# A change to a kernel

A Trainium2 kernel in raw Bass. Each change is traced through the code before it is run; then its result is given, and at the end why.

## The inputs

The reference program's inputs, by name, type and shape:

~~~text
L0_attn_a_hidden_states: float32 [16, 1024, 256]
L0_attn_a_Wq: float32 [256, 256]
L0_attn_a_Wk: float32 [256, 256]
L0_attn_a_Wv: float32 [256, 256]
L0_attn_a_Wb: float32 [256, 4]
L0_attn_a_conv_q_w: float32 [256, 4]
L0_attn_a_conv_k_w: float32 [256, 4]
L0_attn_a_conv_v_w: float32 [256, 4]
L0_attn_a_local_w: float32 [256, 7]
L0_attn_a_mid_w: float32 [256, 25]
L0_attn_a_r_w1: float32 [312, 624]
L0_attn_a_r_b1: float32 [624]
L0_attn_a_r_w2: float32 [624, 16]
L0_attn_a_r_b2: float32 [16]
L0_attn_a_mix_w: float32 [4, 64]
L0_attn_a_onorm_w: float32 [64]
L0_attn_a_Wo: float32 [256, 256]
L0_attn_b_w_qkv: float32 [768, 256]
L0_attn_b_w_out: float32 [256, 256]
L0_ffn_slot_init: float32 [64, 256]
L0_ffn_slot_scale: float32 [64, 1]
L0_ffn_w1: float32 [128, 512]
L0_ffn_b1: float32 [128]
L0_ffn_w2: float32 [64, 128]
L0_ffn_b2: float32 [64]
L0_ffn_gru_wih: float32 [768, 256]
L0_ffn_gru_whh: float32 [768, 256]
L0_ffn_gru_bih: float32 [768]
L0_ffn_gru_bhh: float32 [768]
L0_ffn_wv: float32 [256, 256]
L0_ffn_bv: float32 [256]
L0_ffn_wo: float32 [256, 256]
L0_ffn_bo: float32 [256]
L0_ffn_tau: float32 [1]
~~~

## The kernel

This version passes the check below. Parts that the changes do not touch are left out, as marked.

~~~python
from collections import namedtuple
from contextlib import ExitStack
import numpy as np
import concourse.bass as bass
from concourse import mybir
ALU = mybir.AluOpType
ACT = mybir.ActivationFunctionType
AX = mybir.AxisListType
F32 = mybir.dt.float32
BF16 = mybir.dt.bfloat16
P = 128
SEQS, L, D = 16, 1024, 256
T = L // P
HALVES = D // P
BANK = 512
NB = L // BANK
H, DH = 4, 64
MID, LOCAL = 25, 7
SHIFTS, CG = 4, 32
# ... lines 20 to 29 left out
SLOTS, FH, TOPK = 64, 128, 8
AH, AD = 16, 16
NCOMB = 6
QROWS = NCOMB * AD + 3
NEG = -1.0e30
CHUNK = 32
BLOCKS = P // CHUNK
# ... lines 37 to 52 left out
def clear(nc, s):
    nums = sorted(x.num for x in s)
    first = nums[0]
    for here, after in zip(nums, nums[1:] + [None]):
        if after != here + 1:
            nc.sync.sem_clear(range(first, here + 1))
            first = after
def setup(nc, w, k, ps, s, ones_rows):
    with ExitStack() as tmp:
        def sb(name, shape, dt=F32):
            return tmp.enter_context(nc.sbuf_tensor(name, shape, dt))
# ... lines 64 to 86 left out
        with nc.Block() as block:
            @block.sync
            def _(sp):
# ... lines 90 to 122 left out
                for dst, src in loads:
                    dst = dst if isinstance(dst, bass.AP) else dst[:]
# ... lines 125 to 217 left out
        last = nc.vector.bn_stats(k.stats[:, t, :], x[:, t, :])
    settle(last)
    for t in (2 * u, 2 * u + 1):
        last = nc.vector.bn_aggr(k.mv[:, t, :], k.stats[:, t, :])
# ... lines 222 to 224 left out
def inverse_deviations(nc, k, s, pool):
    for u in range(T // 2):
        pair = slice(2 * u, 2 * u + 2)
        pool.wait_ge(s.var, 2 * (u + 1))
        nc.gpsimd.tensor_tensor(k.rstd[:, pair], k.vare[:, pair], k.mhalf[:, 0:2], ALU.pow).then_inc(s.rstd, 1)
        pool.wait_ge(s.rstd, 2 * u + 1)
        nc.gpsimd.tensor_tensor(k.shift[:, pair], k.rstd[:, pair], k.negm[:, pair], ALU.mult).then_inc(s.rstd, 1)
def normalise_tile(nc, k, x, t):
    return nc.scalar.activation(k.xn[:, t, 0:D], x[:, t, :], ACT.Identity, bias=k.shift[:, t:t + 1],
                                scale=k.rstd[:, t:t + 1])
# ... lines 235 to 240 left out
def add_with_statistics(nc, k, s, dve, settle, out, base=None):
# ... lines 242 to 246 left out
def keep_warm(nc, k, scratch, n):
    for _ in range(n):
        nc.tensor.matmul(scratch, k.identb[:, 0:P], k.identb[:], start=True, stop=True)
# ... lines 250 to 262 left out
def next_tokens(k):
    return k.qT[:].rearrange("p a l -> p (a l)").rearrange("p (t d) -> p t d", t=T)
def next_statistics(nc, k, s, settle, u):
    pair = slice(2 * u, 2 * u + 2)
    for t in (2 * u, 2 * u + 1):
        last = nc.vector.bn_stats(k.next_stats[:, t, :], k.x0[:, t, :])
    settle(last)
    for t in (2 * u, 2 * u + 1):
        last = nc.vector.bn_aggr(k.next_mv[:, t, :], k.next_stats[:, t, :])
    settle(last)
    nc.vector.tensor_scalar(k.next_negm[:, pair], k.next_mv[:, pair, 0], -1.0, None, ALU.mult).then_inc(s.next_var, 1)
    nc.vector.tensor_scalar(k.next_vare[:, pair], k.next_mv[:, pair, 1], EPS, None, ALU.add).then_inc(s.next_var, 1)
def next_deviations(nc, k, s, pool):
    for u in range(T // 2):
        pair = slice(2 * u, 2 * u + 2)
        pool.wait_ge(s.next_var, 2 * (u + 1))
        nc.gpsimd.tensor_tensor(k.next_rstd[:, pair], k.next_vare[:, pair], k.mhalf[:, 0:2], ALU.pow).then_inc(s.next_rstd, 1)
# ... lines 280 to 290 stand in the diff
def turn_next_pe(nc, k, ps, s, n):
    for a in range(HALVES):
        for i in range(BANK // P):
            last = nc.tensor.transpose(ps[:, NEXT[n][a], i * P:(i + 1) * P],
                                       next_tokens(k)[:, n * (BANK // P) + i, a * P:(a + 1) * P], k.ident[:])
        last.then_inc(s.next_turned, 1)
def turn_next_act(nc, k, ps, s, act, n):
    for a in range(HALVES):
        act.wait_ge(s.next_turned, HALVES * n + a + 1)
        nc.scalar.activation(k.xnT[:, a, n * BANK:(n + 1) * BANK], ps[:, NEXT[n][a], :], ACT.Copy).then_inc(s.next_kept, 1)
def project_key_pe(nc, k, ps, s, pe, u):
    a, n = KEYS[u]
    pe.wait_ge(s.next_kept, HALVES * (n + 1))
    for c in range(HALVES):
        last = nc.tensor.matmul(ps[:, KEY_BANKS[u], :], k.wk[:, c, a * P:(a + 1) * P], k.xnT[:, c, n * BANK:(n + 1) * BANK],
                                start=(c == 0), stop=(c == HALVES - 1))
    last.then_inc(s.key_ps, 1)
def keep_key_act(nc, k, ps, s, act, u):
    a, n = KEYS[u]
    act.wait_ge(s.key_ps, u + 1)
    nc.scalar.activation(k.pre[:, 0, a, 3 + n * BANK:3 + (n + 1) * BANK], ps[:, KEY_BANKS[u], :], ACT.Copy).then_inc(s.key_kept, 1)
def key_tap_act(nc, k, s, act, a):
    act.wait_ge(s.padded, 1)
# ... lines 314 to 324 stand in the diff
                keep_key_act(nc, k, ps, s, act, u)
            for a in range(HALVES):
                key_tap_act(nc, k, s, act, a)
        @block.vector
        def _(dve):
# ... lines 330 to 351 stand in the diff
    def two_squares(flat):
        both = flat.rearrange("p (s i j) -> p s i j", i=CHUNK, j=CHUNK)
        return both[:, 0], both[:, 1]
    return (*two_squares(TT.rearrange("p t n -> p (t n)")[:, 0:2 * CHUNK * CHUNK]),
            *two_squares(m.local_tm.rearrange("p t d -> p (t d)")))
def substitute(nc, dve, settle, tensors, columns):
    block_a, product, X, _ = tensors
    for j in columns:
        rows, solved = slice(j + 1, CHUNK), slice(0, j + 1)
        shape = [P, CHUNK - 1 - j, j + 1]
        settle(nc.vector.tensor_tensor(product[:, rows, solved], X[:, j:j + 1, solved].to_broadcast(shape),
                                       block_a[:, rows, j:j + 1].to_broadcast(shape), ALU.mult))
        last = nc.vector.tensor_tensor(X[:, rows, solved], X[:, rows, solved], product[:, rows, solved], ALU.add)
# ... lines 365 to 371 stand in the diff
    accs = [channel_major(m.k_tm[:]), channel_major(m.v_tm), channel_major(m.mid_tm)]
    BEHIND = 2 * (3 + L) + 2
    sq = [channel_major(m.local_tm),
          pre[:].rearrange("p i a l -> p (i a l)")[:, BEHIND:BEHIND + HALVES * L].rearrange("p (a l) -> p a l", a=HALVES)]
    rows_of = [k.x1[:, 0:2, :].rearrange("p t d -> p (t d)"), m.mid_tm[:, 0:2, :].rearrange("p t d -> p (t d)")]
# ... lines 377 to 383 stand in the diff
    tensors = substitution_tensors(m, TT)
    block_a, product, X, XT = tensors
# ... lines 386 to 397 left out
    with nc.Block() as block:
        @block.gpsimd
        def _(pool):
            nc.gpsimd.memset(rep[:, :, 0:PAD + SHIFTS - 1], 0.0).then_inc(s.padded, 1)
            pool.wait_ge(s.rows_ps, 1)
            nc.gpsimd.memset(X, 0.0).then_inc(s.unit, 1)
            pool.wait_ge(s.unit, 1)
            nc.gpsimd.memset(X.rearrange("p i j -> p (i j)")[:, 0:CHUNK * CHUNK:CHUNK + 1], 1.0).then_inc(s.unit, 1)
            pool.wait_ge(s.ss, 1)
            nc.gpsimd.tensor_tensor(m.rn[:, 0, :], m.ss[:, 0, :], k.mhalf[:, 0:T * H], ALU.pow).then_inc(lc.rnorm, 1)
            pool.wait_ge(s.turned, T)
            pool.wait_ge(s.rep0, 16 * SHIFTS * (P // CG))
            pool.wait_ge(s.rep1, 16 * SHIFTS * (P // CG))
            nc.gpsimd.memset(Xd[:], 0.0).then_inc(lc.zeroed, 1)
            pool.wait_ge(s.rows_ps, 2)
            nc.gpsimd.memset(TT[:, scratch:], 0.0).then_inc(lc.zeroed, 1)
            pool.wait_ge(s.ss, 2)
            nc.gpsimd.tensor_tensor(m.rn[:, 1, :], m.ss[:, 1, :], k.mhalf[:, 0:T * H], ALU.pow).then_inc(lc.rnorm, 1)
            pool.wait_ge(lc.inverse, 1)
            nc.gpsimd.memset(TT[:, 0:scratch], 0.0).then_inc(lc.zeroed, 1)
        @block.sync
        def _(sp):
            def copies(a, shifts):
                sp.wait_ge(s.silu, HALVES + a + 1)
                for sh in shifts:
                    for g in range(P // CG):
                        sp.dma_start(rep[CG * sh:CG * (sh + 1), a * (P // CG) + g, PAD + sh:PAD + L],
                                     vT[CG * g:CG * (g + 1), a, 0:L - sh]).then_inc((s.rep0, s.rep1)[a], 16)
            sp.wait_ge(s.padded, 1)
            copies(0, range(SHIFTS))
            sp.wait_ge(s.a, T)
            for b in range(BLOCKS):
# ... lines 430 to 440 stand in the diff
            sp.dma_start(bounce[2].rearrange("b g r c -> (b g) r c"), XT).then_inc(lc.turned_out, 16)
            sp.wait_ge(lc.inverse_out, 16)
            sp.wait_ge(lc.zeroed, 1)
# ... lines 444 to 456 stand in the diff
                for n in range(NB):
                    u = ((i - 1) * HALVES + a) * NB + n
                    if u >= 4:
                        pe.wait_ge(s.pre, u - 3)
                    for c in range(HALVES):
                        last = nc.tensor.matmul(ps[:, u % 4, :], w[:, c, a * P:(a + 1) * P],
                                                k.xnT[:, c, n * BANK:(n + 1) * BANK],
                                                start=(c == 0), stop=(c == HALVES - 1))
                    last.then_inc(s.proj, 1)
            def betas():
                for n in range(NB):
                    for a in range(HALVES):
                        nc.tensor.matmul(ps[rows(2 * n + a), ROWS[0], :], k.wb[:, a, :],
                                         k.xnT[:, a, n * BANK:(n + 1) * BANK], start=True, stop=False, skip_group_check=True)
            def sums_of_squares(i):
                pe.wait_ge(s.squared, HALVES * (i + 1))
                for n in range(NB):
                    for a in range(HALVES):
                        last = nc.tensor.matmul(ps[rows(2 * n + a), ROWS[i], :], k.ones2[:],
# ... lines 476 to 484 left out
            def to_token_major(i):
# ... lines 486 to 498 stand in the diff
                for j in range(2):
                    t = 2 * u + j
                    for h in range(H):
# ... lines 502 to 504 left out
                        last = nc.tensor.matmul(ps[:, GRAM[u] + h % 2, col:col + P], kt, kt,
                                                start=(j == 0 and h < 2), stop=True, skip_group_check=True)
                last.then_inc(s.gram, 1)
            def turn_path(c, some):
                for v in some:
                    pe.wait_ge(*((lc.tm, v + 1) if c else (s.tm, T)))
# ... lines 511 to 513 left out
                                                       out_cm(aa, (2 * v + j) * P, P), k.ident[:])
                    last.then_inc(lc.turned, 1)
# ... lines 516 to 539 stand in the diff
                    pe.wait_ge((s.rep0, s.rep1)[a], 16 * SHIFTS * (P // CG))
                if u >= 4:
                    pe.wait_ge(lc.evac, u - 3)
                for j in range(steps):
                    for g in range(P // CG):
                        gg = a * (P // CG) + g
                        last = nc.tensor.matmul(
                            ps[CG * g:CG * (g + 1), 4 + u % 4, :], k.stack[:, (base + j) * GROUPS + gg, :],
                            rep[:, gg, PAD + n * BANK - SHIFTS * j:PAD + (n + 1) * BANK - SHIFTS * j],
                            start=(j == 0), stop=(j == steps - 1))
                last.then_inc(lc.conv, 1)
                if u == 1:
                    pe.wait_ge(s.tm, T)
# ... lines 553 to 555 left out
                if u == 4:
                    pe.wait_ge(lc.evac, 4)
                    pe.wait_ge(s.ss, 2)
                    turn_path(0, range(T // 2))
                if u == 6:
                    pe.wait_ge(lc.evac, 6)
                    turn_path(1, range(T // 4))
            pe.wait_ge(lc.evac, 8)
            turn_path(1, range(T // 4, T // 2))
# ... lines 565 to 572 stand in the diff
                        act.wait_ge(s.conv, a + 1)
                    nc.scalar.activation(pre[:, i % 2, a, 3 + n * BANK:3 + (n + 1) * BANK], ps[:, u % 4, :],
                                         ACT.Copy).then_inc(s.pre, 1)
            def first_tap(i, a):
                act.wait_ge(s.pre, ((i - 1) * HALVES + a + 1) * NB)
                nc.scalar.activation(accs[i][:, a, :], pre[:, i % 2, a, 0:L], ACT.Copy,
                                     scale=k.cw[:, TAPS[i], a, 0:1]).then_inc(s.tap, 1)
            def silu(i, a):
                act.wait_ge(s.conv, HALVES * i + a + 1)
                nc.scalar.activation(outs[i][:, a, :], accs[i][:, a, :], ACT.Silu).then_inc(s.silu, 1)
            def square(i, a):
                act.wait_ge(s.silu, HALVES * 2 * i + a + 1)
                nc.scalar.activation(sq[i][:, a, :], outs[2 * i][:, a, :], ACT.Square).then_inc(s.squared, 1)
            def keep_rows(i):
                act.wait_ge(s.rows_ps, i + 1)
                nc.scalar.activation(rows_of[i], ps[:, ROWS[i], :], ACT.Copy).then_inc(s.rows, 1)
# ... lines 589 to 595 stand in the diff
                act.wait_ge(lc.conv, u + 1)
                nc.scalar.activation(out_cm(a, n * BANK, BANK), ps[:, 4 + u % 4, :].rearrange("p (r d) -> p r d", d=D),
                                     ACT.Copy).then_inc(lc.evac, 1)
            def keep_path(c, dst, some):
                for v in some:
# ... lines 601 to 616 stand in the diff
            first_tap(2, 0)
            evacuate(2, 1)
            first_tap(2, 1)
            to_token_major(0, m.k_tm[:])
            to_token_major(1, m.v_tm)
            silu(2, 0)
            act.wait_ge(s.tm, T)
            nc.scalar.activation(m.ev[:], m.v_tm, ACT.Square).then_inc(lc.square, 1)
            silu(2, 1)
            for a in range(HALVES):
                square(1, a)
            keep_unit(0)
            keep_unit(1)
            keep_rows(1)
            keep_unit(2)
            keep_unit(3)
            keep_path(0, m.mid_tm, range(T // 2))
            keep_unit(4)
# ... lines 635 to 647 stand in the diff
            def convolve(i):
                tap, acc = TAPS[i], accs[i]
                for a in range(HALVES):
                    if i:
                        dve.wait_ge(s.tap, HALVES * (i - 1) + a + 1)
                    src = pre[:, i % 2, a, :]
                    for j in range(1, 4):
# ... lines 655 to 658 left out
                        else:
                            ins.then_inc(s.conv, 1)
# ... lines 661 to 666 left out
            dve.wait_ge(s.tanh, 1)
# ... lines 668 to 678 left out
            def feature_sums(i, path):
                dve.wait_ge(lc.square, i + 1)
                nc.vector.tensor_reduce(early[:, :, 3 - i, :], m.ev[:].rearrange("p t (h d) -> p t h d", h=H), AX.X, ALU.add)\
                    .then_inc(lc.summed, 1)
                nc.vector.tensor_reduce(early[:, :, 1 - i, :], path.rearrange("p t (h d) -> p t h d", h=H), AX.X, ALU.add)
            feature_sums(0, m.v_tm)
            dve.wait_ge(s.unit, 2)
            dve.wait_ge(lc.blocks, 16)
            settle(substitute(nc, dve, settle, tensors, range(CHUNK // 2)))
# ... lines 688 to 695 stand in the diff
            settle(nc.vector.tensor_tensor(m.e[:], m.rn[:, 0, :], m.beta[:], ALU.mult))
            nc.vector.tensor_tensor(m.ev[:].rearrange("p t (h d) -> p (t h) d", h=H),
                                    m.v_tm[:].rearrange("p t (h d) -> p (t h) d", h=H), bc(m.e[:], DH), ALU.mult)
    clear(nc, io)
    clear(nc, s)
    clear(nc, lc)
LAGS = (0, 1, 1, 1, 1, 2)
def delta_rule(nc, k, m, A, TT, ps, s):
    Xd = m.delta_tm[:].rearrange("p t (h n) -> p (t h) n", n=2 * CHUNK)
    C, HALF = CHUNK, 2 * CHUNK
    B0, B1, B2, B3 = (slice(C * b, C * (b + 1)) for b in range(BLOCKS))
    TOP, LOW = slice(0, HALF), slice(HALF, P)
    KSU, O, ST, KQ, AT_T, L5, L6 = 0, 1, 2, (3, 4), 5, 6, 7
    with ExitStack() as tmp:
        def sb(name, shape):
            return tmp.enter_context(nc.sbuf_tensor(name, shape, F32))
# ... lines 712 to 715 left out
        S = sb("dr_s", [P, HALVES, P])
# ... lines 717 to 721 left out
        def bank(b, n, first=0):
# ... lines 723 to 732 left out
        with nc.Block() as block:
            @block.gpsimd
            def _(pool):
                nc.gpsimd.memset(AT5[:], 0.0).then_inc(s.zeroed, 1)
                nc.gpsimd.memset(Z[:], 0.0).then_inc(s.zeroed, 1)
                nc.gpsimd.memset(S[:], 0.0).then_inc(s.zeroed, 1)
                for t0, _, _, _, _, t in steps:
                    if t0 < T:
                        if t0 >= 2:
                            pool.wait_ge(s.summed, t0 - 1)
                        for n, (i, j) in enumerate(((0, 1), (0, 2), (1, 2))):
                            nc.gpsimd.tensor_tensor(squares[:, t0 % 2, 1 + n, :], paths[i][:, t0, :], paths[j][:, t0, :],
                                                    ALU.mult).then_inc(s.products, 1)
                    if t >= 0:
                        pool.wait_ge(s.o_out, t + 1)
                        if t >= 2:
                            pool.wait_ge(s.d_summed, t - 1)
                        for n in range(3):
                            nc.gpsimd.tensor_tensor(with_delta[:, t % 2, 1 + n, :], m.delta_tm[:, t, :], paths[n][:, t, :],
                                                    ALU.mult).then_inc(s.d_products, 1)
            @block.tensor
            def _(pe):
# ... lines 755 to 758 left out
                for t0, t1, t2, t3, t4, t in steps:
# ... lines 760 to 777 left out
                    if t0 < T:
                        if t4 > 0:
                            pe.wait_ge(s.t6, t4)
                        elif t0 > 0:
                            pe.wait_ge(s.at6, t0)
                        for h in range(H):
                            last = nc.tensor.transpose(at[:, h], tile(A, t0)[:, h], k.ident[:])
                        last.then_inc(s.at_ps, 1)
                    if t >= 0:
                        if t:
                            pe.wait_ge(s.o_out, t)
                        for a in range(HALVES):
                            nc.tensor.matmul(ps[:, O, a * P:(a + 1) * P], m.qT[:, a, t * P:(t + 1) * P], S[:, a, :],
                                             start=(a == 0), stop=False, skip_group_check=True)
# ... lines 792 to 797 stand in the diff
                        if t2 > 0:
                            pe.wait_ge(s.x10, t2)
                            pe.wait_ge(s.t01, t2)
                            pe.wait_ge(s.t23, t2)
                        for h in range(H):
                            last = nc.tensor.matmul(y5[:, h], AT5[:, t1 % 2, h, :], Xd[:, t1 * H + h, 0:C],
                                                    start=(h == 0), stop=True, skip_group_check=True)
                        last.then_inc(s.y5_ps, 1)
# ... lines 806 to 815 left out
                    if 0 <= t2 < T:
                        pe.wait_ge(s.z, 2 * min(t1 + 1, T))
# ... lines 818 to 842 left out
                    if 0 <= t3 < T:
# ... lines 844 to 846 left out
                        pe.wait_ge(s.at6, t3 + 1)
# ... lines 848 to 853 left out
                    if 0 <= t4 < T:
# ... lines 855 to 858 left out
                        pe.wait_ge(s.at6, min(t0 + 1, T))
# ... lines 860 to 965 left out
def route(nc, k, m, ps, s):
    with ExitStack() as tmp:
        def sb(name, shape):
            return tmp.enter_context(nc.sbuf_tensor(name, shape, F32))
# ... lines 970 to 978 left out
        with nc.Block() as block:
            @block.scalar
            def _(act):
# ... lines 982 to 984 left out
                for n in range(NB):
                    for c in range(HC):
# ... lines 987 to 989 left out
                        nc.scalar.activation(h1T[0:rows, c, n * BANK:(n + 1) * BANK], ps[0:rows, 2 + u % 4, :], ACT.Silu,
                                             bias=k.rb1[0:rows, c:c + 1]).then_inc(s.h1, 1)
# ... lines 992 to 1069 left out
def mix_and_project(nc, k, m, ps, s):
    with ExitStack() as tmp:
        def sb(name, shape):
            return tmp.enter_context(nc.sbuf_tensor(name, shape, F32))
# ... lines 1074 to 1077 left out
        scale = sb("mi_scale", [P, T * H])
# ... lines 1079 to 1086 left out
        with nc.Block() as block:
# ... lines 1088 to 1115 left out
            def _(act):
                for n in range(NB):
                    for a in range(HALVES):
                        act.wait_ge(s.mixed, HALVES * n + a + 1)
                        nc.scalar.activation(sqT[:, a, half(n)], ps[:, HALVES * n + a, :], ACT.Square,
                                             scale=k.mixc[:, a:a + 1]).then_inc(s.square, 1)
# ... lines 1122 to 1128 left out
            def _(pe):
# ... lines 1130 to 1158 left out
                def project(n):
                    pe.wait_ge(s.ot, HALVES * (n + 1))
                    for t in range(n * TN, (n + 1) * TN):
                        for a in range(HALVES):
                            last = nc.tensor.matmul(ps[:, 4 + t // 2, (t % 2) * D:(t % 2 + 1) * D], oT[:, a, t * P:(t + 1) * P],
                                                    k.wo[:, a, :], start=(t % 2 == 0 and a == 0), stop=(a == HALVES - 1),
                                                    skip_group_check=True)
                        if t % 2:
                            last.then_inc(s.out, 1)
# ... lines 1168 to 1180 left out
def slot_ffn(nc, k, ps, s, tag, io, store=None, load=None):
    with ExitStack() as tmp:
        def sb(name, shape):
            return tmp.enter_context(nc.sbuf_tensor(name, shape, F32))
# ... lines 1185 to 1201 left out
        values = sb(f"{tag}_values", [SLOTS, D])
        with nc.Block() as block:
            @block.tensor
            def _(pe):
# ... lines 1206 to 1268 left out
                last.then_inc(s.values_ps, 1)
                pe.wait_ge(s.values, 1)
# ... lines 1271 to 1283 left out
            def _(act):
                for n in range(NB):
                    act.wait_ge(s.h_ps, n + 1)
                    nc.scalar.activation(hT[:, n * BANK:(n + 1) * BANK], ps[:, n, :], ACT.Gelu,
                                         bias=k.hbias[:, 0:1]).then_inc(s.h, 1)
# ... lines 1289 to 1297 left out
                for n in range(NB):
                    act.wait_ge(s.at_ps, n + 1)
                    nc.scalar.activation(alphaT[:, n * BANK:(n + 1) * BANK], ps[0:SLOTS, 4 + n, :],
                                         ACT.Copy).then_inc(s.alphat, 1)
                act.wait_ge(s.rz_in, 1)
                nc.scalar.activation(rz[:], rz[:], ACT.Tanh, scale=0.5).then_inc(s.rz, 1)
                act.wait_ge(s.n_in, 1)
                nc.scalar.activation(new[:], new[:], ACT.Tanh).then_inc(s.n, 1)
                if store is not None:
# ... lines 1307 to 1309 left out
                if store is None:
                    normalise_and_turn(nc, k, ps, s, act, 4)
# ... lines 1312 to 1317 stand in the diff
                settle(last)
                nc.vector.tensor_tensor(alpha[:], lg[:], top[:, :, 0:1].to_broadcast([P, T, SLOTS]),
# ... lines 1320 to 1326 left out
                settle(nc.vector.tensor_reduce(total[:], alpha[:], AX.X, ALU.add))
# ... lines 1328 to 1330 left out
                nc.vector.tensor_reduce(alpha_sum[:], alpha[:].rearrange("p t n -> p n t"), AX.X, ALU.add)\
                    .then_inc(s.alpha_sum, 1)
                dve.wait_ge(s.gathered, 1)
                nc.vector.tensor_copy(giT[:].rearrange("p a n -> p (a n)"), ps[:, 6, 0:HALVES * SLOTS]).then_inc(s.git, 1)
# ... lines 1335 to 1340 stand in the diff
                dve.wait_ge(s.gates, 2)
                settle(nc.vector.scalar_tensor_tensor(gates_n[:], ps[0:SLOTS, 1, 0:D], wsum[:, 0:1], k.bihn[:], ALU.mult,
# ... lines 1343 to 1346 left out
                settle(nc.vector.tensor_scalar(fresh[:], rz[:, D:2 * D], -0.5, 0.5, ALU.mult, ALU.add))
                settle(nc.vector.scalar_tensor_tensor(carried[:], rz[:, D:2 * D], 1.0, k.hs[:], ALU.add, ALU.mult))
# ... lines 1349 to 1358 stand in the diff
                        turned_dve(nc, k, ps, s, dve, 4, n)
                else:
                    for u in range(T // 2):
                        dve.wait_ge(s.out, u + 1)
                        xs = k.x1[:, 2 * u:2 * u + 2, :].rearrange("p t d -> p (t d)")
                        nc.vector.tensor_tensor(xs, xs, ps[:, u, :], ALU.add).then_inc(s.x_out, 1)
# ... lines 1365 to 1370 stand in the diff
            @block.sync
            def _(sp):
                if store is None:
                    sp.dma_start(k.x0[:], load).then_inc(io.loaded, 16)
                else:
                    for n in range(NB):
                        half = slice(n * (T // NB), (n + 1) * (T // NB))
                        sp.wait_ge(s.x_out, (n + 1) * (T // 2 // NB))
                        sp.dma_start(store[:, half], k.x1[:, half]).then_inc(io.stored, 16)
    clear(nc, s)
GH = 4
AG = AH // GH
NBUF = 3
# ... lines 1384 to 1388 left out
RATIO = float(AD) ** -0.5
# ... lines 1390 to 1422 left out
def slot_use_of_max(op):
# ... lines 1424 to 1430 stand in the diff
        qs = sb("sa_qs", [P, NBUF, GH, L], BF16)
# ... lines 1432 to 1441 left out
        pt = k.pre[:].rearrange("p i a l -> p (i a l)")[:, 0:2 * GH * BANK].rearrange("p (b j l) -> p b j l", b=2, j=GH)
# ... lines 1443 to 1466 left out
        def max_pe(pe, first, end):
            for n in range(first, end):
                g, op = n // NOPS, MAX_OPS[n % NOPS]
                if g == 0 and n in (0, FIRST_HALF_OPS):
                    pe.wait_ge((stacked[0], s.stacked_late)[n // FIRST_HALF_OPS], 16 * 2 * NCOMB)
                if g and n % NOPS == 0:
                    pe.wait_ge(stacked[g], 16 * 2 * NCOMB)
# ... lines 1474 to 1566 left out
        def exp_act(act, gs):
# ... lines 1568 to 1571 left out
            for j in range(GH):
                act.wait_ge(s.scores, gs * GH + j + 1)
                nc.scalar.activation(pt[:, gs % 2, j, off:BANK], ring_bank(ring_use(gs, j))[:, off:], ACT.Exp,
                                     scale=RATIO).then_inc(s.ring_out, 1)
        def mask_pool(pool, gs):
# ... lines 1577 to 1579 left out
            nc.gpsimd.affine_select(block, block, [[0, GH], [1, P]], ALU.is_ge, 0.0, base=0,
                                    channel_multiplier=-1).then_inc(s.masked, 1)
        def sums_pe(pe, gs):
            g, (n, kt) = gs // NSTEPS, STEPS[gs % NSTEPS]
            off = max(0, kt * P - n * BANK)
            if kt == 0 and g * NB + n:
                pe.wait_ge(s.o_out, g * NB + n)
            if on_diagonal(gs):
                pe.wait_ge(s.masked, sum(on_diagonal(g) for g in range(gs + 1)))
# ... lines 1589 to 1594 left out
            last.then_inc(s.sums, 1)
        def sums_dve(dve, h):
            dve.wait_ge(s.sums, end_step(h) + 1)
            if h:
                dve.wait_ge(s.osb_turned, h)
            nc.vector.tensor_copy(osb[:], ps[:, SUM_BANK, :]).then_inc(s.o_out, 1)
        def turn_sums_pe(pe, h):
            pe.wait_ge(s.o_out, h + 1)
# ... lines 1603 to 1606 left out
        def turn_sums_dve(dve, settle, h):
            g, n = h // NB, h % NB
            bank = give(dve)[:, 0, :].rearrange("p (i j c) -> p i j c", i=BANK // P, j=GH)
            dve.sem_inc(s.osb_turned, 1)
# ... lines 1611 to 1636 left out
        with nc.Block() as block:
            @block.gpsimd
            def _(pool):
                settle = chain_of(pool, s.pool)
                nc.gpsimd.memset(va[:, :, :, AD:AD + 1], 1.0).then_inc(s.const, 1)
                for u in range(2 * HALVES * NB):
                    i, a, n = unit(u)
                    cols = slice(n * BANK, (n + 1) * BANK)
# ... lines 1645 to 1651 stand in the diff
                        split_max_pool(pool, settle, TURNS[gs + 1])
                    if on_diagonal(gs):
# ... lines 1654 to 1656 left out
            def _(pe):
# ... lines 1658 to 1711 left out
                last.then_inc(s.turned, 1)
                pe.wait_ge(s.ot1, 1)
# ... lines 1714 to 1718 left out
                keep_warm(nc, k, ps[:, SUM_BANK, :], 10)
                turn_pe(nc, k, ps, s, pe, RING_BANK, 1)
            @block.scalar
            def _(act):
# ... lines 1723 to 1728 stand in the diff
                        nc.scalar.activation(part(u, 0), ps[:, u % 4, :], ACT.Copy).then_inc(s.first, 1)
# ... lines 1730 to 1741 stand in the diff
                        turn_max_act(act, TURNS[gs])
                    exp_act(act, gs)
                act.wait_ge(s.turned, 1)
                nc.scalar.activation(oT[:, 1, BANK:L], ps[:, RING_BANK, :], ACT.Copy).then_inc(s.ot1, 1)
                normalise_and_turn(nc, k, ps, s, act, RING_BANK)
            @block.vector
            def _(dve):
                settle = chain_of(dve, s.dve)
                for u in range(2 * HALVES * NB):
                    i, a, n = unit(u)
# ... lines 1752 to 1760 stand in the diff
                    if gs - 1 in HALVES_DONE:
                        sums_dve(dve, HALVES_DONE[gs - 1])
# ... lines 1763 to 1785 left out
            def _(sp):
                def stack(g, which, cols, done):
                    a, low = g // 2, (g % 2) * GH * AD
                    sp.wait_ge((s.first, s.second, s.third)[which], done)
                    for dst, src, order in ((qs, parts[0], Q_PARTS), (ks, parts[1], K_PARTS)):
                        for c in range(NCOMB):
                            if order[c] == which:
                                sp.dma_start(dst[AD * c:AD * (c + 1), g % NBUF, :, cols],
                                             src[low:low + GH * AD, which, a, cols])\
                                    .then_inc(s.stacked_late if cols.start else stacked[g], 16)
# ... lines 1796 to 1805 left out
                sp.dma_start(ks[NCOMB * AD:QROWS], ones_rows).then_inc(s.ones, 16)
# ... lines 1807 to 1820 left out
        clear(nc, stacked)
        clear(nc, s)
COMMON = "dve var rstd xn_normed xn_turned"
SET_OF = {"su": 1, "pc": 2, "dr": 1, "ro": 0, "mi": 1, "ff": 0, "sa": 1}
LENT_BY = {"ro": "pc"}
SETUP_SEMS = "loaded all_in const prepared hs pe back kept mix_square"
# ... lines 1827 to 1841 stand in the diff
        def sf(name, shape):
            return first.enter_context(nc.sbuf_tensor(name, shape, F32))
        paths = sf("paths", [P, PATHS, T, D])
        m = named(
            "DeltaTensors",
            kT=sf("kT", [P, HALVES, L]), qT=k.qT,
            paths=paths, local_tm=paths[:, 0], mid_tm=paths[:, 1], v_tm=paths[:, 2], delta_tm=paths[:, 3],
# ... lines 1849 to 1853 left out
        with ExitStack() as inner:
            pre = k.pre
# ... lines 1856 to 1867 stand in the diff
        def sb(name, shape, dt=F32):
            return ctx.enter_context(nc.sbuf_tensor(name, shape, dt))
        ps = ctx.enter_context(nc.psum_tensor("ps", [P, 8, BANK], F32))
        k = named(
            "Constants",
            wq=sb("wq", [P, HALVES, D]), wk=sb("wk", [P, HALVES, D]), wv=sb("wv", [P, HALVES, D]),
# ... lines 1874 to 1886 left out
            mhalf=sb("mhalf", [P, 2 * T * H]),
            pre=sb("pre", [P, 2, HALVES, 3 + L]), k_tm=sb("k_tm", [P, T, D]), qT=sb("qT", [P, HALVES, L]),
            next_stats=sb("next_stats", [P, T, 6]), next_mv=sb("next_mv", [P, T, 2]), next_vare=sb("next_vare", [P, T]),
            next_negm=sb("next_negm", [P, T]), next_shift=sb("next_shift", [P, T]), next_rstd=sb("next_rstd", [P, T]),
            x0=sb("x0", [P, T, D]), x1=sb("x1", [P, T, D]), xn=sb("xn", [P, T, D + 1]), xnT=sb("xnT", [P, HALVES, L]),
# ... lines 1892 to 1894 left out
        ones_rows = nc.dram_tensor("ones_rows", [QROWS - NCOMB * AD, NBUF, GH, L], BF16, kind="Internal").ap()
        with ExitStack() as early:
            setup(nc, w, k, ps, sems(nc, early, "su", SETUP_SEMS, common[SET_OF["su"]]), ones_rows)
# ... lines 1898 to 1900 left out
        stacked = [ctx.enter_context(nc.semaphore(f"sa_stacked{g}")) for g in range(AG)]
        next_x_view = w["x"].rearrange("b (t p) d -> b p t d", p=P)
        y_view = y.rearrange("b (t p) d -> b p t d", p=P)
        bounce = nc.dram_tensor("bounce", [3, BLOCKS, T * H, CHUNK, CHUNK], F32, kind="Internal").ap()
        with nc.Block() as block:
            @block.sync
# ... lines 1907 to 1913 stand in the diff
            @block.sync
            def _(sp):
                sp.wait_ge(s["io"].loaded, 16)
                sp.wait_ge(s["io"].stored, 16 * NB)
def laid_out(inputs):
    def a(name):
        return np.asarray(inputs[name])
    def lags(w, taps, steps):
        padded = np.zeros((D, SHIFTS * steps), w.dtype)
        padded[:, :taps] = w[:, ::-1]
        return padded.reshape(GROUPS, CG, steps, SHIFTS).transpose(3, 1, 2, 0).reshape(P, steps * GROUPS)
# ... lines 1925 to 1970 left out
~~~

## The check

Each version is built for the chip and then run in the instruction-level simulator with its race detector on. The run must end, and the outputs must be finite and agree with the reference within bounds. A version can fail by a data race, a semaphore race, a deadlock, NaN or inf, wrong values, a read of memory that it has not written, or a refusal by the build. The simulator fills memory that was never written with NaN and refuses most reads of bytes that still belong to an earlier tile.

## Change 1, to the kernel above

~~~diff
--- before.py
+++ after.py
@@ -280,11 +280,9 @@
         pool.wait_ge(s.next_rstd, 2 * u + 1)
         nc.gpsimd.tensor_tensor(k.next_shift[:, pair], k.next_rstd[:, pair], k.next_negm[:, pair],
                                 ALU.mult).then_inc(s.next_rstd, 1)
-def next_normalise(nc, k, s, act):
-    for t in range(T):
-        act.wait_ge(s.next_rstd, 2 * (t // 2 + 1))
-        nc.scalar.activation(next_tokens(k)[:, t, :], k.x0[:, t, :], ACT.Identity, bias=k.next_shift[:, t:t + 1],
-                             scale=k.next_rstd[:, t:t + 1]).then_inc(s.next_normed, 1)
+def next_normalise_tile(nc, k, t):
+    return nc.scalar.activation(next_tokens(k)[:, t, :], k.x0[:, t, :], ACT.Identity, bias=k.next_shift[:, t:t + 1],
+                                scale=k.next_rstd[:, t:t + 1])
 KEYS = [(a, n) for n in range(NB) for a in range(HALVES)]
 KEY_BANKS = (0, 1, 4, 5)
 NEXT = ((4, 5), (6, 7))
@@ -314,11 +312,13 @@
     act.wait_ge(s.key_kept, HALVES + a + 1)
     acc = k.k_tm[:].rearrange("p t d -> p (t d)").rearrange("p (a l) -> p a l", a=HALVES)
     nc.scalar.activation(acc[:, a, :], k.pre[:, 0, a, 0:L], ACT.Copy, scale=k.cw[:, 1, a, 0:1])
-def first_norm(nc, k, ps, sa, s, io):
+def first_norm(nc, k, ps, s, io):
     with nc.Block() as block:
         @block.scalar
         def _(act):
-            next_normalise(nc, k, sa, act)
+            for t in range(T):
+                act.wait_ge(s.next_rstd, 2 * (t // 2 + 1))
+                next_normalise_tile(nc, k, t).then_inc(s.next_normed, 1)
             for n in range(NB):
                 turn_next_act(nc, k, ps, s, act, n)
             for u in range(len(KEYS)):
@@ -330,22 +330,21 @@
             settle = chain_of(dve, s.dve)
             dve.wait_ge(io.loaded, 16)
             for u in range(T // 2):
-                next_statistics(nc, k, sa, settle, u)
+                next_statistics(nc, k, s, settle, u)
         @block.gpsimd
         def _(pool):
             nc.gpsimd.memset(k.pre[:, :, :, 0:3], 0.0).then_inc(s.padded, 1)
-            next_deviations(nc, k, sa, pool)
+            next_deviations(nc, k, s, pool)
         @block.tensor
         def _(pe):
             for n in range(NB):
-                pe.wait_ge(sa.next_normed, (n + 1) * (BANK // P))
+                pe.wait_ge(s.next_normed, (n + 1) * (BANK // P))
                 turn_next_pe(nc, k, ps, s, n)
             for u in range(len(KEYS)):
                 if u >= HALVES:
                     pe.wait_ge(s.next_kept, HALVES * NB)
                 project_key_pe(nc, k, ps, s, pe, u)
     clear(nc, s)
-    clear(nc, sa)
 def early_features(m):
     return m.prob[:].rearrange("p n c -> p (n c)").rearrange("p (t f h) -> p t f h", t=T, h=H)
 def substitution_tensors(m, TT):
@@ -365,7 +364,7 @@
         if j < columns[-1]:
             settle(last)
     return last
-def project_and_convolve(nc, k, m, rep, pre, A, TT, bounce, ps, s, lc, io):
+def project_and_convolve(nc, k, m, rep, pre, A, TT, bounce, ps, s, lc, io, inverse_in):
     def channel_major(ap):
         return ap.rearrange("p t d -> p (t d)").rearrange("p (a l) -> p a l", a=HALVES)
     vT = channel_major(m.delta_tm)
@@ -377,7 +376,8 @@
     outs = [m.kT, vT, m.qT]
     ROWS, PICKED = (7, 0), (6, 1)
     TAPS = (1, 2, 0)
-    GRAM = (4, 0, 2, 4)
+    GRAM = (4, 2, 0, 4)
+    TURN = (0, 1, 6, 7)
     NT = BANK // P
     PICKS = (4 * H, 2 * H)
     Xd = m.delta_tm
@@ -430,11 +430,11 @@
                 part = slice(CHUNK * b, CHUNK * (b + 1))
                 sp.dma_start(bounce[0, b].rearrange("g r c -> r g c"),
                              by_blocks(A, P)[part, :, part]).then_inc(s.blocks_out, 16)
-            copies(1, range(SHIFTS // 2))
+            copies(1, range(1))
             sp.wait_ge(s.blocks_out, 16 * BLOCKS)
             sp.wait_ge(s.conv, 3 * HALVES)
             sp.dma_start(block_a, bounce[0].rearrange("b g r c -> (b g) r c")).then_inc(lc.blocks, 16)
-            copies(1, range(SHIFTS // 2, SHIFTS))
+            copies(1, range(1, SHIFTS))
             sp.wait_ge(lc.inverse, 1)
             sp.dma_start(bounce[1].rearrange("b g r c -> (b g) r c"), X).then_inc(lc.inverse_out, 16)
             sp.wait_ge(lc.inverse, 2)
@@ -444,13 +444,12 @@
             for b in range(BLOCKS - 1):
                 left = CHUNK * (b % 2)
                 sp.dma_start(by_blocks(Xd, 2 * CHUNK)[rows(b), :, left:left + CHUNK],
-                             bounce[1, b].rearrange("g r c -> r g c")).then_inc(lc.inverse_in, 16)
+                             bounce[1, b].rearrange("g r c -> r g c")).then_inc(inverse_in, 16)
             sp.wait_ge(lc.turned_out, 16)
             sp.wait_ge(lc.zeroed, 3)
             for b in range(BLOCKS):
                 sp.dma_start(by_blocks(TT, P)[rows(b), :, rows(b)],
-                             bounce[2, b].rearrange("g r c -> r g c")).then_inc(lc.inverse_in, 16)
-            sp.wait_ge(lc.inverse_in, 16 * (2 * BLOCKS - 1))
+                             bounce[2, b].rearrange("g r c -> r g c")).then_inc(inverse_in, 16)
         @block.tensor
         def _(pe):
             def project(i, w, a):
@@ -486,13 +485,13 @@
                 pe.wait_ge(s.silu, HALVES * (i + 1))
                 for u in range(T // 2):
                     if i == 0:
-                        pe.wait_ge(s.a, (4, 4, 6, 6)[u])
-                        pe.wait_ge(s.pre, 2 * HALVES * NB)
+                        pe.wait_ge(s.a, 6)
+                        pe.wait_ge(s.tanh, 1)
                     else:
                         pe.wait_ge(s.tm, u + 1)
                     for j in range(2):
                         for a in range(HALVES):
-                            last = nc.tensor.transpose(ps[:, u, j * D + a * P:j * D + (a + 1) * P],
+                            last = nc.tensor.transpose(ps[:, TURN[u], j * D + a * P:j * D + (a + 1) * P],
                                                        outs[i][:, a, (2 * u + j) * P:(2 * u + j + 1) * P], k.ident[:])
                     last.then_inc(s.turned, 1)
             def gram(u):
@@ -516,24 +515,24 @@
             for a in range(HALVES):
                 project(1, k.wv, a)
             betas()
-            for a in range(HALVES):
-                project(2, k.wq, a)
+            project(2, k.wq, 0)
             sums_of_squares(0)
             pe.wait_ge(s.silu, HALVES)
             gram(0)
             pick(0)
-            pe.wait_ge(s.pre, 6)
+            pe.wait_ge(s.pre, HALVES * NB)
             gram(1)
-            pe.wait_ge(s.pre, 2 * HALVES * NB)
+            pe.wait_ge(s.pre, HALVES * NB + NB)
             gram(2)
-            keep_warm(nc, k, ps[:, ROWS[0], :], 3)
             pe.wait_ge(s.a, 2)
             gram(3)
+            pe.wait_ge(s.a, 4)
+            project(2, k.wq, 1)
             for i in range(2):
                 to_token_major(i)
-            keep_warm(nc, k, ps[:, ROWS[0], :], 4)
+            pe.wait_ge(s.a, T)
+            keep_warm(nc, k, ps[:, 4, :], 4)
             pe.wait_ge(s.padded, 1)
-            pe.wait_ge(s.a, T)
             for u, (c, a, n) in enumerate(units):
                 steps, base = ((MID_STEPS, 0), (LOCAL_STEPS, MID_STEPS))[c]
                 if u in (0, NB):
@@ -565,8 +564,8 @@
             keep_warm(nc, k, ps[:, 4, :], 8)
         @block.scalar
         def _(act):
-            def evacuate(i, a):
-                for n in range(NB):
+            def evacuate(i, a, some=range(NB)):
+                for n in some:
                     u = ((i - 1) * HALVES + a) * NB + n
                     act.wait_ge(s.proj, u + 1)
                     if i == 2:
@@ -589,7 +588,7 @@
             def to_token_major(i, dst):
                 for u in range(T // 2):
                     act.wait_ge(s.turned, i * (T // 2) + u + 1)
-                    nc.scalar.activation(dst[:, 2 * u:2 * u + 2, :].rearrange("p t d -> p (t d)"), ps[:, u, :],
+                    nc.scalar.activation(dst[:, 2 * u:2 * u + 2, :].rearrange("p t d -> p (t d)"), ps[:, TURN[u], :],
                                          ACT.Copy).then_inc(s.tm, 1)
             def keep_unit(u):
                 a, n = units[u][1:]
@@ -601,16 +600,20 @@
                     act.wait_ge(lc.turned, c * (T // 2) + v + 1)
                     nc.scalar.activation(dst[:, 2 * v:2 * v + 2, :].rearrange("p t d -> p (t d)"),
                                          ps[:, v, :], ACT.Copy).then_inc(lc.tm, 1)
-            for a in range(HALVES):
-                evacuate(1, a)
-                first_tap(1, a)
-                silu(0, a)
-            silu(1, 0)
+            nc.scalar.activation(m.e[:, 0:1], k.mhalf[:, 0:1], ACT.Silu)
+            evacuate(1, 0, range(1))
+            silu(0, 0)
+            evacuate(1, 0, range(1, NB))
+            first_tap(1, 0)
+            silu(0, 1)
+            evacuate(1, 1)
+            first_tap(1, 1)
             for a in range(HALVES):
                 square(0, a)
-            silu(1, 1)
+            silu(1, 0)
             act.wait_ge(io.stored, 16 * NB)
             keep_rows(0)
+            silu(1, 1)
             evacuate(2, 0)
             act.wait_ge(s.ss, 1)
             nc.scalar.activation(by_halves(m.beta[:]), picked(0, 1), ACT.Tanh, scale=0.5).then_inc(s.tanh, 1)
@@ -635,13 +638,13 @@
             act.wait_ge(lc.summed, 1)
             act.wait_ge(lc.tm, T // 2)
             nc.scalar.activation(m.ev[:], m.mid_tm, ACT.Square).then_inc(lc.square, 1)
-            keep_unit(5)
-            keep_unit(6)
+            act.wait_ge(lc.inverse, 1)
+            nc.scalar.activation(XT, X.rearrange("p i j -> p j i"), ACT.Copy).then_inc(lc.inverse, 1)
+            for u in range(5, 8):
+                keep_unit(u)
             act.wait_ge(lc.inverse_out, 16)
             act.wait_ge(lc.turned_out, 16)
-            keep_path(1, m.local_tm, range(T // 4))
-            keep_unit(7)
-            keep_path(1, m.local_tm, range(T // 4, T // 2))
+            keep_path(1, m.local_tm, range(T // 2))
         @block.vector
         def _(dve):
             settle = chain_of(dve, s.dve)
@@ -688,8 +691,6 @@
             dve.wait_ge(s.picked, 2)
             nc.vector.tensor_scalar(by_halves(m.ss[:, 1, :]), picked(1, 0), 1e-12, None, ALU.add).then_inc(s.ss, 1)
             substitute(nc, dve, settle, tensors, range(CHUNK // 2, CHUNK - 1)).then_inc(lc.inverse, 1)
-            dve.wait_ge(lc.inverse, 1)
-            nc.vector.tensor_copy(XT, X.rearrange("p i j -> p j i")).then_inc(lc.inverse, 1)
             feature_sums(1, m.mid_tm)
             dve.wait_ge(lc.summed, 2)
             dve.wait_ge(lc.rnorm, 1)
@@ -792,6 +793,8 @@
                     if 0 <= t1 < T:
                         if t == -1:
                             keep_warm(nc, k, ps[:, O, :], 4)
+                        if t1 == 0:
+                            pe.wait_ge(s.inverse_in, 16 * (2 * BLOCKS - 1))
                         pe.wait_ge(s.at5, 2 * (t1 + 1))
                         if t1:
                             pe.wait_ge(s.z, 2 * t1)
@@ -1312,6 +1315,10 @@
             @block.vector
             def _(dve):
                 settle = chain_of(dve, s.dve)
+                def statistics_of_next(u):
+                    if store is None:
+                        dve.wait_ge(io.loaded, 16)
+                        next_statistics(nc, k, s, settle, u)
                 dve.wait_ge(s.logits, 1)
                 for t in range(T):
                     last = nc.vector.max(top[:, t, :], lg[:, t, :])
@@ -1335,6 +1342,7 @@
                 dve.wait_ge(s.weighed, 1)
                 settle(nc.vector.tensor_scalar(wsum[:], ps[0:SLOTS, 3, 0:1], 1e-8, None, ALU.add))
                 settle(nc.vector.reciprocal(wsum[:], wsum[:]))
+                statistics_of_next(0)
                 dve.wait_ge(s.gates, 1)
                 nc.vector.scalar_tensor_tensor(rz[:], ps[0:SLOTS, 0, :], wsum[:, 0:1], k.grz[:], ALU.mult,
                                                ALU.add).then_inc(s.rz_in, 1)
@@ -1349,10 +1357,13 @@
                 dve.wait_ge(s.n, 1)
                 settle(nc.vector.tensor_tensor(mem[:], new[:], fresh[:], ALU.mult))
                 nc.vector.tensor_tensor(mem[:], mem[:], carried[:], ALU.add).then_inc(s.mem, 1)
+                statistics_of_next(1)
                 dve.wait_ge(s.memt_ps, 1)
                 nc.vector.tensor_copy(memT[:].rearrange("p a n -> p (a n)"), ps[:, 6, 0:HALVES * SLOTS]).then_inc(s.memt, 1)
+                statistics_of_next(2)
                 dve.wait_ge(s.values_ps, 1)
                 nc.vector.tensor_tensor(values[:], ps[0:SLOTS, 7, 0:D], k.bvo[:], ALU.add).then_inc(s.values, 1)
+                statistics_of_next(3)
                 if store is None:
                     add_with_statistics(nc, k, s, dve, settle, lambda u: ps[:, u, :])
                     for n in range(NB):
@@ -1365,6 +1376,7 @@
             @block.gpsimd
             def _(pool):
                 if store is None:
+                    next_deviations(nc, k, s, pool)
                     inverse_deviations(nc, k, s, pool)
                 else:
                     nc.gpsimd.memset(k.pre[:, :, :, 0:3], 0.0).then_inc(s.padded, 1)
@@ -1424,7 +1436,7 @@
     gs = next(gs for gs in range(AG * NSTEPS) if max_ops_before(gs + 1) > op)
     return slot_uses_before(gs) + op - max_ops_before(gs) if op >= max_ops_before(0) else op
 OUT_STEP = end_step(AG * NB - 2) + 3
-def softmax_attention(nc, k, ps, s, stacked, ones_rows, io):
+def softmax_attention(nc, k, ps, s, stacked, ones_rows):
     with ExitStack() as tmp:
         def sb(name, shape, dt=F32):
             return tmp.enter_context(nc.sbuf_tensor(name, shape, dt))
@@ -1645,7 +1657,6 @@
                     pool.wait_ge(s.second, u + 1)
                     nc.gpsimd.tensor_tensor(parts[i][:, 2, a, cols], rest[:, u, :], parts[i][:, 1, a, cols],
                                             ALU.subtract).then_inc(s.third, 1)
-                next_deviations(nc, k, s, pool)
                 split_max_pool(pool, settle, 0)
                 for gs in range(AG * NSTEPS):
                     if gs + 1 in TURNS:
@@ -1723,6 +1734,8 @@
                 def part(u, which):
                     i, a, n = unit(u)
                     return parts[i][:, which, a, n * BANK:(n + 1) * BANK]
+                for t in range(T // 2):
+                    next_normalise_tile(nc, k, t)
                 for u in range(2 * HALVES * NB + 1):
                     if u < 2 * HALVES * NB:
                         act.wait_ge(s.qk_ps, u + 1)
@@ -1730,12 +1743,13 @@
                     if u:
                         act.wait_ge(s.rest, u)
                         nc.scalar.activation(part(u - 1, 1), rest[:, u - 1, :], ACT.Copy).then_inc(s.second, 1)
+                for t in range(T // 2, T):
+                    next_normalise_tile(nc, k, t)
                 for u in range(T // 2):
                     act.wait_ge(s.v_ps, u + 1)
                     nc.scalar.activation(va[:, 2 * u:2 * u + 2, :, 0:AD],
                                          ps[:, 4 + u, :].rearrange("p (t h d) -> p t h d", t=2, h=AH),
                                          ACT.Copy).then_inc(s.v_out, 1)
-                next_normalise(nc, k, s, act)
                 act.wait_ge(s.third, 2 * HALVES * NB)
                 for gs in range(AG * NSTEPS):
                     if gs in TURNS:
@@ -1752,9 +1766,6 @@
                     dve.wait_ge(s.first, u + 1)
                     nc.vector.tensor_tensor(rest[:, u, :], ps[:, u % 4, :],
                                             parts[i][:, 0, a, n * BANK:(n + 1) * BANK], ALU.subtract).then_inc(s.rest, 1)
-                    if u % 2:
-                        dve.wait_ge(io.loaded, 16)
-                        next_statistics(nc, k, s, settle, u // 2)
                 max_dve(dve, 0, max_ops_before(0))
                 for gs in range(AG * NSTEPS):
                     max_dve(dve, max_ops_before(gs), max_ops_before(gs + 1))
@@ -1827,15 +1838,15 @@
 SEMS = {
     "io": "loaded stored",
     "pc": "padded proj pre tap conv silu squared rows_ps rows picked tanh ss gram a turned tm blocks_out unit rep0 rep1",
-    "lc": "blocks square summed conv evac turned tm zeroed rnorm inverse inverse_out turned_out inverse_in",
-    "dr": "zeroed products square summed d_products d_square d_summed at_ps at5 at6 y5_ps z "
+    "lc": "blocks square summed conv evac turned tm zeroed rnorm inverse inverse_out turned_out",
+    "dr": "inverse_in zeroed products square summed d_products d_square d_summed at_ps at5 at6 y5_ps z "
           "x_ps x10 t01 t23 y6_ps y6 t_ps t6 kq attn ks r u_ps u s_ps state o o_out",
     "ro": "feats ft_ps ft h1_ps h1 partial_ps partial logits shifted exp",
     "mi": "part mixed square kept summed scale_in scale wide spread ot out",
     "ff": "h_ps h logits shifted exp alpha gathered alpha_sum weighed at_ps alphat git gates rz_in rz n_in n mem memt_ps memt "
-          "values_ps values out x_out next_turned next_kept padded key_ps key_kept",
+          "values_ps values out x_out next_var next_rstd next_normed next_turned next_kept padded key_ps key_kept",
     "sa": "const ones first second third rest qk_ps v_ps v_out slot_ready slot_free merged split m_turned m_rows0 m_rows1 scores ring_out "
-          "sums o_out osb_turned pool masked stacked_late out turned ot1 next_var next_rstd next_normed",
+          "sums o_out osb_turned pool masked stacked_late out turned ot1",
 }
 def sequence(nc, k, ps, s, stacked, bounce, ones_rows, store, load):
     with ExitStack() as first:
@@ -1856,12 +1867,12 @@
             TT = pre[:].rearrange("p i a l -> p (i a l)")[:, 0:T * H * P].rearrange("p (t n) -> p t n", t=T)
             A = inner.enter_context(nc.sbuf_tensor("A", [P, T, H * P], F32))
             with nc.sbuf_tensor("rep", [P, GROUPS, PAD + L], F32) as rep:
-                project_and_convolve(nc, k, m, rep, pre, A, TT, bounce, ps, s["pc"], s["lc"], s["io"])
+                project_and_convolve(nc, k, m, rep, pre, A, TT, bounce, ps, s["pc"], s["lc"], s["io"], s["dr"].inverse_in)
             delta_rule(nc, k, m, A, TT, ps, s["dr"])
         route(nc, k, m, ps, s["ro"])
         mix_and_project(nc, k, m, ps, s["mi"])
     slot_ffn(nc, k, ps, s["ff"], "ffa", s["io"], load=load)
-    softmax_attention(nc, k, ps, s["sa"], stacked, ones_rows, s["io"])
+    softmax_attention(nc, k, ps, s["sa"], stacked, ones_rows)
     slot_ffn(nc, k, ps, s["ff"], "ffb", s["io"], store=store)
 def build(nc, w, y):
     with ExitStack() as ctx:
@@ -1907,7 +1918,7 @@
             def _(sp):
                 sp.dma_start(k.x0[:], next_x_view[SEQS - 1]).then_inc(s["io"].loaded, 16)
                 sp.sem_inc(s["io"].stored, 16 * NB)
-        first_norm(nc, k, ps, s["sa"], s["ff"], s["io"])
+        first_norm(nc, k, ps, s["ff"], s["io"])
         with nc.Fori(0, SEQS) as b:
             sequence(nc, k, ps, s, stacked, bounce, ones_rows, y_view[b], next_x_view[b])
         with nc.Block() as block:
~~~

### Trace

1. The diff in order.
- `next_normalise` becomes `next_normalise_tile`, which has no wait and no increment.
- `first_norm` uses the "ff" set for next_var, next_rstd and next_normed, and drops `clear(nc, sa)`.
- `project_and_convolve`: GRAM becomes (4, 2, 0, 4) and TURN (0, 1, 6, 7). The copies are split 1 + 3. `inverse_in` comes from the dr set, and its final wait on SP goes.
- PE: `project(2, k.wq, 1)` moves behind gram(3). Waits and warm banks change.
- ACT: a Silu into `m.e[:, 0:1]` is added, silu, evacuate and square are reordered, the XT copy comes from DVE, and keep_unit(7) comes earlier.
- `delta_rule`: PE waits `s.inverse_in` for 16 * 7 = 112 at t1 == 0.
- `slot_ffn`: next statistics on DVE and next deviations on Pool. Both leave `softmax_attention`, where the eight normalise tiles move earlier.
- SEMS moves three names from sa to ff and one from lc to dr, so the sum of names is the same.

2. PSUM banks of the projections. `project` uses bank u % 4. i=1 gives u=0..3 in banks 0..3; project(2,0) gives u=4,5 in banks 0,1 after `s.pre` 1 and 2. gram(1) now writes banks 2,3. Are u=2,3 evacuated? `pe.wait_ge(s.pre, HALVES * NB)` is 4, so yes. gram(2) writes banks 0,1 after `s.pre` 6, which covers u=4,5. gram(3) writes 4,5 after `s.a` 2, the drain of gram(0). project(2,1) writes 2,3 after `s.a` 4, the drain of gram(1). The DVE drain lines are left out; the counts fit two increments per gram in order.

3. Token-major banks. For i=0, TURN[0], TURN[1] are banks 0,1 and need gram(2) drained: `pe.wait_ge(s.a, 6)`. TURN[2] is bank 6 = PICKED[0], read by DVE for ss and by ACT for `m.beta`. ACT waits `s.ss` 1 before the tanh, and PE waits `s.tanh` 1, so both readers are done. TURN[3] is bank 7 = ROWS[0], read by keep_rows(0), which precedes the tanh on ACT's FIFO queue. For i=1, `s.tm` u+1 frees the same bank.

4. Convolution banks 4 + u % 4. u=0 takes bank 4 after `s.a` T, which frees gram(3); the warm matmuls on bank 4 also follow that wait. u=2 and 3 take banks 6 and 7, which ACT reads in to_token_major(1). Could PE overwrite them early? `if u == 1: pe.wait_ge(s.tm, T)` requires all 8 evacuations before u=2. ROWS[1]=0 and PICKED[1]=1 are covered if the left-out lines stand behind that wait.

5. Progress at the moved projection. evacuate(2,0) needs proj 6, which project(2,0) gives. keep_rows(0) needs rows_ps 1, which needs `s.squared` 2; ACT issues both squares before keep_rows(0). The tanh needs ss 1 from pick(0), which precedes gram(1) on PE. DVE then drains grams, PE reaches `s.a` 4, and project(2,1) feeds evacuate(2,1). A cycle would need DVE to run convolve(2) for a=1 before the drain of gram(1); those lines are left out, and nothing printed shows it. silu(1,1) needs conv 4, for which DVE needs tap 2; first_tap(1,1) is earlier on ACT.

6. ACT's opening. evacuate(1,0,range(1)) waits proj 1. silu(0,0) waits conv 1, and convolve(0) has no `s.tap` wait since `if i:` is false. The second evacuation makes pre 2, what first_tap(1,0) needs. The increments still arrive in order u=0,1,2,3. silu order stays 0,0 / 0,1 / 1,0 / 1,1, so `HALVES + a + 1` in `copies` keeps its meaning.

7. The Silu on `m.e[:, 0:1]` reads k.mhalf, a constant. The next printed write of m.e is DVE's product, after `dve.wait_ge(s.tanh, 1)`; the Trainium skill's PSUM page calls the ScalarE queue strict FIFO, and the tanh stands behind the Silu there. Whether m.e has storage of its own is in left-out lines. One column is overwritten in full before its printed use.

8. XT. ACT waits `lc.inverse` 1 (DVE's last substitution), copies, and increments to 2; SP reads X at 1 and XT at 2. Does Pool's memset at 1 hit X? It clears `TT[:, 0:scratch]`, whereas X and XT lie in local_tm. The old sq[0] bytes under XT were read by PE before rows_ps 1, which ACT has waited for.
   Does the new ACT wait close a cycle? DVE needs blocks, unit and `s.picked` 2. The last comes before PE's `s.ss` 2 wait at u=4, and keep_path(0) already depends on that. PE at u=6 waits evac 6, which keep_unit(5) gives after the inverse. DVE does not wait for evac 6. feature_sums(1) needs square 2, which ACT issued earlier.
   With keep_unit(7) before keep_path(1): after u=6 PE needs `lc.tm` 1 and 2 (4 are there), then conv 7 with evac 4, then evac 8. ACT gives that without waiting for turns. keep_path still follows inverse_out and turned_out before writing local_tm.

9. DMAs crossing a block. SP issues three Xd and four TT DMAs and leaves the block. Can someone touch Xd or TT before 112? PE's first printed Xd read is at t1, after the new wait. TT lies in k.pre and Xd in paths, neither released with rep. Pool reads `paths` 0..2 at t0 and delta_tm only at t, after o_out. The Xd memset and TT memsets precede through `lc.zeroed`. `clear(nc, lc)` no longer covers inverse_in; its clear comes at delta_rule's end, after PE has waited for all seven. The DMA page asks for the full count, and 112 is that.

10. slot_ffn "ffa". Pool runs next_deviations first, needing next_var 8; DVE issues all four statistics before add_with_statistics, so inverse_deviations follows without a cycle. Each statistics call waits `io.loaded` 16, and SP starts that load with no wait. wsum is settled before statistics_of_next(0). "ffb" uses none of it, as `store is None` is false. Pool needs next_rstd u-by-u: `2 * u + 1`, starting from zero after the previous clear.

11. softmax_attention. The tiles read next_shift and next_rstd written in the previous block, whose end orders them. They write qT, now the first four before ACT's q/k splits and the other four after them. Does anyone read qT then? The old code wrote it later; rest has 8 x 512 values and cannot fit qT's 2048, and no printed line reads qT there. Parts' storage is left out.

12. first_norm: DVE, Pool, ACT and PE all use s = ff, cleared at its end. Nothing in that block raises an sa semaphore, so no sa clear is missing there.

13. Forecast: no fault follows from the printed lines. The riskiest accesses are the in-flight writes to Xd and TT, closed by `pe.wait_ge(s.inverse_in, 16 * (2 * BLOCKS - 1))`, and bank 6, closed by `pe.wait_ge(s.tanh, 1)`. Left over are the unseen DVE drain order and the storage of m.e and parts. A pass is expected.

Verdict before the run: it passes the check (chance of passing: 80 in 100).

### Result

The version passed the check. It also gave the right result on a Trainium2 chip.

## Why change 1 passed

A near version failed with a data race:

~~~text
PsumBankConflict: PSUM bank conflict (core 0): Activation READ(ps) and the earlier PE WRITE(ps) both use PSUM bank 7, partitions 0-31, and nothing orders them: the earlier instruction is PE instruction #136 and engine Activation is only synchronized with PE instructions through #132.
Prior Instruction I-581 :  PE Matmult out=[dt.float32@ps_set+3584:[[4096, 128], [1, 512]]] in=[dt.bfloat16@identb_set:[[512, 128], [1, 512]], dt.bfloat16@identb_set:[[512, 128], [1, 128]]] start_tensor_calc=True stop_tensor_calc=True tile_size=(128, 128) tile_position=(0, 0) 
[cut]
~~~

From that version to this one:

~~~diff
--- before.py
+++ after.py
@@ -531,7 +531,7 @@
             for i in range(2):
                 to_token_major(i)
-            keep_warm(nc, k, ps[:, ROWS[0], :], 4)
+            pe.wait_ge(s.a, T)
+            keep_warm(nc, k, ps[:, 4, :], 4)
             pe.wait_ge(s.padded, 1)
-            pe.wait_ge(s.a, T)
             for u, (c, a, n) in enumerate(units):
                 steps, base = ((MID_STEPS, 0), (LOCAL_STEPS, MID_STEPS))[c]
~~~

After the last transposes, PE issues `keep_warm(nc, k, ps[:, 4, :], 4)`. ScalarE may then still be copying out of `TURN` banks 0, 1, 6 and 7. Bank 4 is not among them. Its last earlier user is gram(3), in banks 4 and 5, and `pe.wait_ge(s.a, T)` now stands before the warm matmuls, so that gram has been drained (the draining lines are not printed). The next printed writer of bank 4, convolution unit 0, is PE itself.

The near version warmed `ps[:, ROWS[0], :]`, bank 7, which is also `TURN[3]`. The message's prior instruction writes at 3584 = 7 × 512 from `identb`: a warm matmul. PE #136 against a synchronisation through #132 leaves exactly the four warm matmuls, with #132 likely the last transpose, which increments `s.turned`. The ACT read is likely the last copy of `to_token_major(1, m.v_tm)`. It waits for the transpose, but nothing held the warm writes until it had read.

The original kernel also warmed bank 7, but its transposes used `ps[:, u, :]`, banks 0 to 3.

The deciding rule is that two engines' accesses to one bank and quadrant need an order. The message enforces it and the Trainium skill's PSUM page states it.

The trace in hindsight. The forecast was right. Step 4 decided the place that the near version broke: "the warm matmuls on bank 4 also follow that wait", and it put the reuse of banks 6 and 7 behind `pe.wait_ge(s.tm, T)`. It did not spell out that a warm-up in bank 7 would race with the last token-major copy, and step 13 ranked bank 6 and the in-flight DMAs as riskier. Steps 2, 4, 5, 7, 9 and 11 rested partly on left-out lines: the DVE drains and their order, the pick and row lines of the second round, the storage of `m.e` and of `parts`, and the unseen readers in `delta_rule`. The pass settles those doubts for the simulator, and the chip gave the right result.

To carry over. When a change moves PSUM outputs to other banks, recheck each dummy warm-up matmul beside them: its bank needs every earlier reader on another engine to be waited for before the write, including the reader of the transposes just issued.
